# A change to a kernel

A Trainium2 kernel in raw Bass. Each change is traced through the code before it is run; then its result is given, and at the end why.

## The inputs

From the reference program:

~~~python
kernel_name = 'mk_macaron_d1_jaxref_r8_39ad1c'
~~~

The reference program's inputs, by name, type and shape:

~~~text
L0_attn_x: float32 [2, 1024, 128]
L0_attn_Wq: float32 [128, 128]
L0_attn_Wk: float32 [128, 128]
L0_attn_Wv: float32 [128, 128]
L0_attn_Wb: float32 [128, 4]
L0_attn_qc_w: float32 [128, 4]
L0_attn_kc_w: float32 [128, 4]
L0_attn_vc_w: float32 [128, 4]
L0_attn_fir_s: float32 [4, 32, 3]
L0_attn_fir_l: float32 [4, 32, 31]
L0_attn_gW1: float32 [640, 64]
L0_attn_gb1: float32 [64]
L0_attn_gW2: float32 [64, 4]
L0_attn_gb2: float32 [4]
L0_attn_temp: float32 [4]
L0_attn_eps_floor: float32 [4, 4]
L0_attn_onorm_w: float32 [32]
L0_attn_Wo: float32 [128, 128]
L0_ffn_gate_w: float32 [128, 8]
L0_ffn_gate_b: float32 [8]
L0_ffn_w1: float32 [8, 128, 512]
L0_ffn_b1: float32 [8, 512]
L0_ffn_w2: float32 [8, 512, 128]
L0_ffn_b2: float32 [8, 128]
~~~

## The kernel

This version passes the check below. Parts that the changes do not touch are left out, as marked.

~~~python
from contextlib import ExitStack
import concourse.bass as bass
from concourse import mybir
F32 = mybir.dt.float32
I32 = mybir.dt.int32
ALU = mybir.AluOpType
ACT = mybir.ActivationFunctionType
AX = mybir.AxisListType
P = 128
BANK = 512
LN_EPS = 1e-5
class Steps:
    def __init__(self, sem):
        self.sem, self.n = sem, 0
class Chain:
    def __init__(self, eng, steps):
        self.eng, self.steps, self.sem = eng, steps, steps.sem
# ... lines 18 to 24 left out
    def wait(self):
        self.eng.wait_ge(self.sem, self.n)
    def step(self, ins):
        self.link(ins)
        self.wait()
def expert_tiles(cst, mem, banks, NT, NE, F, last, sem, rooms, row0, etile):
    D, FC, MAXT, CAP, NB = P, F // P, NT + NE - 1, NT * P + P, 4
    WIDE = 2 * D + 2
    LOADS = [(0, 1), (1, 1)] + [(g, min(2, MAXT - g)) for g in range(2, MAXT, 2)]
    LOAD_OF = {t: c for c, (g, n) in enumerate(LOADS) for t in range(g, g + n)}
    W1, W2, b2bc, xsort, ident = mem["W1"], mem["W2"], mem["b2bc"], mem["xsort"], cst["ident"]
# ... lines 36 to 42 left out
    def row(t):
        return xs[:, t, D:D + 1].bitcast(I32)
    def load(sp, sorted_rows):
        first_rows = [sp.value_load(row0[0:1, t:t + 1], min_val=0, max_val=NE * CAP) for t in range(2)]
        sorted_rows(sp)
        for c, (g, n) in enumerate(LOADS):
            for t in range(g, g + n):
                r = first_rows[t] if t < 2 else sp.value_load(row0[0:1, t:t + 1], min_val=0, max_val=NE * CAP)
                sp.dma_start(xs[:, t, :], xsort[bass.ds(r, P), :]).then_inc(x_loaded[c], 16)
    def store(gp):
        for t in range(MAXT):
            gp.wait_ge(y_ready, t + 1)
            gp.indirect_dma_start(mem["out"] if last else mem["xnext"], bass.IndirectOffsetOnAxis(row(t), 0), Y[:, t, :], None,
                                  bounds_check=NT * P - 1, oob_is_err=False).then_inc(y_stored, 16)
    def products(pe):
        def turn_rows(t):
# ... lines 59 to 61 left out
            pe.transpose(pX[t % 2][:, 0:P], xs[:, t, 0:D], ident[:]).then_inc(xT_psum, 1)
# ... lines 63 to 70 left out
        def down(t):
            e = pe.value_load(etile[0:1, t:t + 1], min_val=0, max_val=NE - 1)
# ... lines 73 to 75 left out
            for j in range(FC):
                mm = pe.matmul(pY[t % 2][:, 0:D], hT[:, t % 2, j, :], W2[:, bass.ds(e, 1), j, :],
# ... lines 78 to 82 left out
        for t in range(MAXT):
            if t + 2 < MAXT:
                turn_rows(t + 2)
            if t + 1 < MAXT:
                up(t + 1)
            down(t)
    def gelus(act):
# ... lines 90 to 101 left out
        for t in range(MAXT):
            gelu(t)
            if t + 2 < MAXT:
                copy_rows(t + 2)
    def sums(ve):
        experts = {}
        def stage(t):
            experts[t] = ve.value_load(etile[0:1, t:t + 1], min_val=0, max_val=NE - 1)
# ... lines 110 to 112 left out
            ve.tensor_copy(w1s[:, t % NB, :], W1[:, bass.ds(experts[t], 1), :]).then_inc(staged, 1)
        def base_rows(t):
            ve.wait_ge(x_loaded[LOAD_OF[t]], 16 * LOADS[LOAD_OF[t]][1])
            ve.scalar_tensor_tensor(xs[:, t, D + 2:WIDE], b2bc[:, bass.ds(experts[t], 1), :], xs[:, t, D + 1:D + 2],
                                    xs[:, t, D + 2:WIDE], ALU.mult, ALU.add).then_inc(base_ready, 1)
        def take_y(t):
            ve.wait_ge(y_psum, t + 1)
            ve.wait_ge(base_ready, t + 1)
            ve.scalar_tensor_tensor(Y[:, t, :], pY[t % 2][:, 0:D], xs[:, t, D + 1:D + 2],
                                    xs[:, t, D + 2:WIDE], ALU.mult, ALU.add).then_inc(y_ready, 1)
# ... lines 123 to 125 left out
        for t in range(MAXT):
            if t + NB - 1 < MAXT:
                stage(t + NB - 1)
            if t + 1 < MAXT:
# ... lines 130 to 132 left out
        take_y(MAXT - 1)
    return load, store, products, gelus, sums, y_stored
def moe_ffn(nc, cst, mem, banks, NT, NE, F, lead):
    D = P
    FC = F // P
    MAXT = NT + NE - 1
    CAP = NT * P + P
    CT = 4
    NC = NT // CT
    X, xr, b1T, b2bc, a = mem["X"], mem["xr"], mem["b1T"], mem["b2bc"], mem["a"]
    XNT = mem["XNT"]
    xsort = mem["xsort"]
    WIDE = 2 * D + 2
    LASTQ = cst["firT"].shape[2] // 4 - 1
    NB = 4
    ident, before, ones, gw, gb = cst["ident"], cst["before"], cst["ones"], cst["gw"], cst["gb"]
    with ExitStack() as ctx:
        def sb(name, shape, dt=F32):
            return ctx.enter_context(nc.sbuf_tensor(f"{name}_0", shape, dt))
# ... lines 152 to 159 left out
        lg = sb("lg", [P, NT, NE])
        ex = sb("ex", [P, NT, NE])
        pb = sb("pb", [P, NT, NE])
        onehot = sb("onehot", [P, NC, NE, CT])
# ... lines 164 to 166 left out
        base = sb("base", [P, NC + 1, NE])
        slot = sb("slot", [P, NT, NE])
        upto = sb("upto", [P, NC, NE, CT])
        posf = sb("posf", [P, NT])
        pos = sb("pos", [P, NT], I32)
        padrow = sb("padrow", [P, NE], I32)
        zero = sb("zero", [P, NE])
# ... lines 174 to 177 left out
        skip = sb("skip", [P, NE])
        past = sb("past", [P, MAXT, NE])
        jump = sb("jump", [P, MAXT, NE])
        eoff = sb("eoff", [P, MAXT])
        etile = sb("etile", [P, MAXT], I32)
# ... lines 183 to 189 stand in the diff
        Y = sb("Y", [P, MAXT, D])
        var_ready, std_ready, b1_ready = sem("var_ready"), sem("std_ready"), sem("b1_ready")
        xn_ready = sem("xn_ready")
        xnT_psum, xnT_ready = sem("xnT_psum"), sem("xnT_ready")
        gate_done = sem("gate_done")
        shifted, exp_done = sem("shifted"), sem("exp_done")
# ... lines 196 to 199 left out
        pads_in = sem("pads_in")
        row0_ready, etile_ready = sem("row0_ready"), sem("etile_ready")
        scattered = sem("scattered")
        pad_made = sem("pad_made")
        run_load, run_store, run_products, run_gelus, run_sums, y_stored = \
            expert_tiles(cst, mem, banks, NT, NE, F, False, sem, (xs, xT, w1s, hT, Y), row0, etile)
        pT, pGate, pRank = banks[0:2], (banks[2], banks[5]), banks[3:5]
        mv = mem["mv"]
        def tiles(c):
            return slice(c * CT, (c + 1) * CT)
        def chosen(c):
            return onehot[:, c, :, :].rearrange("p e t -> p t e")
        def store_pads(eng, experts):
            eng.wait_ge(pad_made, 1)
# ... lines 214 to 220 stand in the diff
                lead["load_x"](sp)
                sp.dma_start(W1[:, :, 0:F], a["L0_ffn_w1"].rearrange("e d f -> d e f")).then_inc(weights_in, 16)
                sp.dma_start(W2[:], a["L0_ffn_w2"].rearrange("e (j f) d -> f e j d", f=P)).then_inc(weights_in, 16)
                sp.wait_ge(pad_made, 1)
                lead["store_pad"](sp, pad)
                store_pads(sp, range(0, NE, 2))
                sp.wait_ge(row0_ready, 1)
                def sorted_rows(sp):
                    sp.wait_ge(scattered, 16 * NT)
                    sp.wait_ge(pads_in, 16 * NE)
                    sp.wait_ge(mem["pad_stored"], 16)
                run_load(sp, sorted_rows)
                lead["load_attn"](sp)
                sp.wait_ge(y_stored, 16 * MAXT)
                xnext = mem["xnext"].rearrange("(t p) d -> p t d", p=P)
                for c in range(NC):
                    sp.dma_start(X[:, tiles(c), :], xnext[:, tiles(c), :]).then_inc(mem["x_back"][c], 16)
# ... lines 238 to 245 stand in the diff
                for c in range(NC):
                    gp.wait_ge(pos_ready, c + 1)
# ... lines 248 to 253 stand in the diff
            def _(pe):
                def turn(c):
                    for t in range(c * CT, (c + 1) * CT):
                        pe.wait_ge(xn_ready, t + 1)
                        if t % CT == 0 and c >= 2:
                            pe.wait_ge(xnT_ready, c - 1)
                        tr = pe.transpose(pT[c % 2][:, t % CT * P:(t % CT + 1) * P], xr[:, t, 0:D], ident[:])
                    tr.then_inc(xnT_psum, 1)
                def logits(c):
                    pe.wait_ge(xnT_ready, c + 1)
                    if c >= 2:
                        pe.wait_ge(shifted, c - 1)
                    for t in range(c * CT, (c + 1) * CT):
                        mm = pe.matmul(pGate[c % 2][:, t % CT * NE:(t % CT + 1) * NE], XNT[:, t * P:(t + 1) * P], gw[:], start=True, stop=True)
                    mm.then_inc(gate_done, 1)
                def ranks(c):
# ... lines 270 to 272 left out
                    pe.matmul(pRank[c % 2][:, 0:CT * NE], before[:], chosen(c), start=True, stop=False, skip_group_check=True)
                    pe.wait_ge(upto_ready, c + 1)
                    pe.matmul(pRank[c % 2][:, NE:(CT + 1) * NE], ones[:], upto[:, c, :, :].rearrange("p e t -> p t e"),
# ... lines 276 to 290 left out
                lead["turn_bias"](pe)
                lead["taps"](pe, 0, 3)
# ... lines 293 to 295 left out
                lead["products"](pe)
            @block.scalar
            def _(act):
                lead["scalar"](act)
# ... lines 300 to 305 left out
                def exp(c):
                    act.wait_ge(shifted, c + 1)
                    act.activation(ex[:, tiles(c), :], lg[:, tiles(c), :], ACT.Exp).then_inc(exp_done, 1)
# ... lines 309 to 321 left out
                lead["take_bias"](act)
                act.wait_ge(mem["bias_ready"], 3)
                act.activation(W1[:, :, F:F + FC], b1T[:], ACT.Copy).then_inc(b1_ready, 1)
                lead["take_taps"](act, 0, 3)
                run_gelus(act)
                lead["take_products"](act)
                act.wait_ge(var_ready, NC + 1)
                act.activation(rstd[:], vare[:], ACT.Sqrt).then_inc(std_ready, 1)
                lead["take_taps"](act, LASTQ, LASTQ + 1)
            @block.vector
            def _(ve):
                ch = Chain(ve, cst["dve_steps"])
                def variance(c):
                    moments(ve, X, mem, ch, c * CT, (c + 1) * CT, mem["x_in"])
                    ve.tensor_scalar(vare[:, tiles(c)], mv[:, tiles(c), 1], LN_EPS, None, ALU.add).then_inc(var_ready, 1)
                def normalise(c):
                    ve.wait_ge(std_ready, c + 1)
                    ch.step(ve.reciprocal(rstd[:, tiles(c)], rstd[:, tiles(c)]))
                    for t in range(c * CT, (c + 1) * CT):
                        ve.tensor_scalar(xr[:, t, 0:D], X[:, t, :], mv[:, t, 0:1], rstd[:, t:t + 1],
                                         ALU.subtract, ALU.mult).then_inc(xn_ready, 1)
                def ebc(ap):
                    return ap.unsqueeze(2).to_broadcast([P, CT, NE])
                def shift(c):
                    ve.wait_ge(gate_done, c + 1)
                    if c == 0:
                        ve.wait_ge(mem["small_in"], 64)
                        ve.wait_ge(mem["consts"], 3)
                    ch.step(ve.tensor_tensor(lg[:, tiles(c), :], pGate[c % 2][:, 0:CT * NE].rearrange("p (t e) -> p t e", e=NE),
                                             gb[:].unsqueeze(1).to_broadcast([P, CT, NE]), ALU.add))
# ... lines 352 to 366 stand in the diff
                def place(c):
                    ve.wait_ge(ranks_done, c + 1)
                    ve.wait_ge(ranks_read, c + 1)
                    ve.wait_ge(onehot_ready, c + 1)
                    part = slot[:, tiles(c), :]
                    ch.step(ve.tensor_tensor(part, pRank[c % 2][:, 0:CT * NE].rearrange("p (t e) -> p t e", e=NE),
                                             base[:, c, :].unsqueeze(1).to_broadcast([P, CT, NE]), ALU.add))
                    ve.tensor_tensor(base[:, c + 1, :], pRank[c % 2][:, CT * NE:(CT + 1) * NE], base[:, c, :], ALU.add).then_inc(ranks_read, 1)
                    ch.step(ve.tensor_tensor(part, part, chosen(c), ALU.mult))
                    ch.step(ve.tensor_reduce(posf[:, tiles(c)], part, AX.X, ALU.add))
                    ve.tensor_copy(pos[:, tiles(c)], posf[:, tiles(c)]).then_inc(pos_ready, 1)
                ve.memset(zero[:], 0.0)
# ... lines 379 to 400 stand in the diff
                ch.step(ve.tensor_tensor(cnt[:], base[:, NC, :], base[:, 0, :], ALU.subtract))
                ch.step(ve.tensor_tensor(over[:], cnt[:].unsqueeze(2).to_broadcast([P, NE, NT]),
                                         cst["tilestart"][:, 0:NT].unsqueeze(1).to_broadcast([P, NE, NT]), ALU.is_gt))
                ch.step(ve.tensor_reduce(ntile[:], over[:], AX.X, ALU.add))
                ve.tensor_scalar(skip[:], ntile[:], -float(P), float(CAP), ALU.mult, ALU.add)
                ch.step(ve.tensor_tensor_scan(tend[:], ntile[:], zero[:], 0.0, ALU.add, ALU.add))
                ch.step(ve.tensor_tensor(past[:], cst["tileno"][:].unsqueeze(2).to_broadcast([P, MAXT, NE]),
                                         tend[:].unsqueeze(1).to_broadcast([P, MAXT, NE]), ALU.is_ge))
                ch.step(ve.tensor_tensor(jump[:], past[:], skip[:].unsqueeze(1).to_broadcast([P, MAXT, NE]), ALU.mult))
                ch.step(ve.tensor_reduce(row0f[:], jump[:], AX.X, ALU.add))
                ch.step(ve.tensor_tensor(row0f[:], row0f[:], cst["tilestart"][:], ALU.add))
                ch.step(ve.tensor_scalar(row0f[:], row0f[:], float(NE * CAP), None, ALU.min))
                ve.tensor_copy(row0[:], row0f[:]).then_inc(row0_ready, 1)
                ch.step(ve.tensor_reduce(eoff[:], past[:], AX.X, ALU.add))
                ch.step(ve.tensor_scalar(eoff[:], eoff[:], float(NE - 1), None, ALU.min))
                ve.tensor_copy(etile[:], eoff[:]).then_inc(etile_ready, 1)
# ... lines 417 to 421 left out
                lead["finish"](ve)
# ... lines 423 to 427 left out
def moments(ve, X, mem, ch, first, end, arrived=None):
# ... lines 429 to 438 left out
    NT, NG, TB = B * L // P, B * L // BANK, 4
# ... lines 440 to 445 left out
        def sb(name, shape, dt=F32):
            return ctx.enter_context(nc.sbuf_tensor(f"a_{name}", shape, dt))
# ... lines 448 to 472 left out
        def tiles(c):
            return slice(c * TB, (c + 1) * TB)
# ... lines 475 to 670 left out
def attn_delta(nc, cst, mem, banks, B, L, NH):
    C = 32
    NT, TB, DK = B * L // P, 4, P // NH
    CT = P // C
# ... lines 675 to 685 left out
    with ExitStack() as ctx:
        def sb(name, shape, dt=F32):
            return ctx.enter_context(nc.sbuf_tensor(f"d_{name}", shape, dt))
# ... lines 689 to 744 left out
        with nc.Block() as block:
# ... lines 746 to 949 left out
            def _(gp):
# ... lines 951 to 957 left out
                for k in range(f.shape[1]):
                    for b in range(B):
                        lag = f.shape[1] - 1 - k
                        src, coef = line(VP[:, b, PAD - lag:PAD - lag + L]), f[:, k:k + 1].unsqueeze(2).to_broadcast([P, L // P, P])
# ... lines 962 to 969 left out
                gp.tensor_tensor(VB[:].rearrange("p t (h d) -> p (t h) d", h=NH), V[:].rearrange("p t (h d) -> p (t h) d", h=NH),
                                 mem["beta"][:].rearrange("p t h -> p (t h)").unsqueeze(2).to_broadcast([P, NT * NH, DK]), ALU.mult).then_inc(pool_made, 1)
# ... lines 972 to 986 left out
            def _(ve):
                ch = Chain(ve, cst["dve_steps"])
                def stacked(ap):
                    return ap.unsqueeze(1).to_broadcast([P, TB * CT, C])
# ... lines 991 to 1004 left out
                def v_max(c):
                    part = slice(c * TB, (c + 1) * TB)
                    ve.tensor_reduce(mem["ST"][:, part, 1, 3, :], V[:, part, :].rearrange("p t (h d) -> p t h d", h=NH), AX.X, ALU.max)
                def v_squares(c):
                    part = slice(c * TB, (c + 1) * TB)
                    ve.wait_ge(pool_made, SQUARES + c // 2 + 1)
                    ve.tensor_reduce(mem["ms"][:, part, 3, :], VSQ[:, c % 2 * TB:(c % 2 + 1) * TB, :].rearrange("p t (h d) -> p t h d", h=NH),
# ... lines 1012 to 1020 left out
                for i in range(STEPS):
# ... lines 1022 to 1024 left out
                    mask = cst["quarter"][:, i // NG, :].rearrange("p (a n) -> p a n", n=C).unsqueeze(1).to_broadcast([P, TB * NH, CT, C])
# ... lines 1026 to 1036 left out
                def mask_scores(g, pair):
                    if g == NG - 1 and pair == 0:
                        ve.wait_ge(tt_psum, STEPS + NG)
                    for h in range(2 * pair, 2 * pair + 2):
                        n = g * NH + h
                        ve.wait_ge(m_psum, n + 1)
                        ve.tensor_tensor(M[g].rearrange("p (t h) c -> p t h c", h=NH)[:, :, h, :], banks[4 + n % 2][:].rearrange("p (t c) -> p t c", c=P),
                                         cst["mmask"][:].unsqueeze(1).to_broadcast([P, TB, P]), ALU.mult).then_inc(m_ready, 1)
# ... lines 1045 to 1064 left out
                def subtract(b, n):
                    c, tile = n % CT, b * TH + n // CT
# ... lines 1067 to 1077 left out
                def short_stats(c):
                    part = slice(c * TB, (c + 1) * TB)
                    for dst, src, op in ((mem["ST"][:, part, 1, 0, :], FSt, ALU.max), (mem["ms"][:, part, 0, :], SQF, ALU.add)):
                        ve.tensor_reduce(dst, src[:, part, :].rearrange("p t (h d) -> p t h d", h=NH), AX.X, op)
# ... lines 1082 to 1084 left out
                for g in range(NG):
# ... lines 1086 to 1088 left out
                    ve.tensor_tensor(DEL[:, g * TB:(g + 1) * TB, :].rearrange("p t (h d) -> p (t h) d", h=NH),
                                     banks[4 + g][:].rearrange("p (r d) -> p r d", d=DK),
                                     rnq[:, g * TB:(g + 1) * TB, :].rearrange("p t h -> p (t h)").unsqueeze(2).to_broadcast([P, TB * NH, DK]), ALU.mult)
def attn_mix(nc, cst, mem, banks, B, L, NH, route):
    NT, NG, TB, DK = B * L // P, B * L // BANK, 4, P // NH
    NB, NP = 4, NH // 2
# ... lines 1095 to 1099 left out
    D, NE, MAXT, CAP, xsort = P, route["NE"], route["MAXT"], route["CAP"], mem["xsort"]
    W1, W2, pad, padrow, base, row0, etile = (route[n] for n in ("W1", "W2", "pad", "padrow", "base", "row0", "etile"))
    F, FC = W2.shape[2] * P, W2.shape[2]
    with ExitStack() as ctx:
        def sb(name, shape, dt=F32):
            return ctx.enter_context(nc.sbuf_tensor(f"m_{name}", shape, dt))
# ... lines 1106 to 1113 left out
        lg = sb("lg", [P, NT, NH, NB])
        mx = sb("mx", [P, NT, NH])
        ex = sb("ex", [P, NT, NH, NB])
        MIX = XN
        part1, part2, part3 = (sb(f"part{k}", [P, TB, P]) for k in (1, 2, 3))
# ... lines 1119 to 1123 left out
        rlg, rex, pb = (sb(n, [P, NT, NE]) for n in ("rlg", "rex", "pb"))
# ... lines 1125 to 1127 left out
        pos = route["pos"]
        zero, cnt, ntile, tend, skip = (sb(n, [P, NE]) for n in ("zero", "cnt", "ntile", "tend", "skip"))
        over = sb("over", [P, NE, NT])
        past, jump = sb("past", [P, MAXT, NE]), sb("jump", [P, MAXT, NE])
        eoff, row0f = sb("eoff", [P, MAXT]), sb("row0f", [P, MAXT])
# ... lines 1133 to 1138 left out
        shifted, exp_done = sem("shifted"), sem("exp_done")
# ... lines 1140 to 1146 left out
        choice_psum, choice_shifted, choice_exp = sem("choice_psum"), sem("choice_shifted"), sem("choice_exp")
        onehot_ready, upto_ready = sem("onehot_ready"), sem("upto_ready")
        ranks_done, ranks_read = sem("ranks_done"), sem("ranks_read")
        pos_ready, padrow_ready, pad_made = sem("pos_ready"), sem("padrow_ready"), sem("pad_made")
        weights_in, scattered, pads_in = sem("weights_in"), sem("scattered"), sem("pads_in")
        row0_ready, etile_ready, b1_ready = sem("row0_ready"), sem("etile_ready"), sem("b1_ready")
        run_load, run_store, run_products, run_gelus, run_sums, y_stored = \
            expert_tiles(cst, mem, banks, NT, NE, F, True, sem, route["rooms"], row0, etile)
# ... lines 1155 to 1160 left out
        def tiles(c):
            return slice(c * TB, (c + 1) * TB)
        def cols(c):
            return slice(c * BANK, (c + 1) * BANK)
        def chosen(c):
            return onehot[:, c, :, :].rearrange("p e t -> p t e")
        def store_pads(eng, experts):
            eng.wait_ge(pad_made, 1)
# ... lines 1169 to 1175 stand in the diff
                sp.dma_start(W1[:, :, 0:F], mem["a"]["L0_ffn_w1"].rearrange("e d f -> d e f")).then_inc(weights_in, 16)
                sp.dma_start(W2[:], mem["a"]["L0_ffn_w2"].rearrange("e (j f) d -> f e j d", f=P)).then_inc(weights_in, 16)
                store_pads(sp, range(0, NE, 2))
                def sorted_rows(sp):
                    sp.wait_ge(scattered, 16 * NT)
                    sp.wait_ge(pads_in, 16 * NE)
                sp.wait_ge(row0_ready, 1)
                run_load(sp, sorted_rows)
                sp.wait_ge(y_stored, 16 * MAXT)
            @block.tensor
            def _(pe):
# ... lines 1187 to 1247 left out
                def turn_normalised(c):
# ... lines 1249 to 1251 left out
                    else:
                        pe.wait_ge(choice_shifted, c)
# ... lines 1254 to 1322 left out
            def _(act):
# ... lines 1324 to 1341 left out
                def exp(c):
                    act.wait_ge(shifted, c + 1)
                    act.activation(ex[:, tiles(c), :, :], lg[:, tiles(c), :, :], ACT.Exp).then_inc(exp_done, 1)
# ... lines 1345 to 1373 left out
                def choice(c):
                    act.wait_ge(choice_shifted, c + 1)
                    act.activation(rex[:, tiles(c), :], rlg[:, tiles(c), :], ACT.Exp).then_inc(choice_exp, 1)
# ... lines 1377 to 1435 left out
            def weight(c, br):
                return ex[:, tiles(c), :, :].rearrange("p t h b -> p (t h) b")[:, :, br:br + 1].to_broadcast([P, TB * NH, DK])
            @block.gpsimd
            def _(gp):
                for c in range(NG):
                    if c >= 2:
# ... lines 1442 to 1449 stand in the diff
                    gp.wait_ge(x_copied, c + 1)
                    gp.wait_ge(xn_ready, c + 1 if c < NG - 1 else NG + 1)
                    for t in range(c * TB, (c + 1) * TB):
                        gp.indirect_dma_start(xsort, bass.IndirectOffsetOnAxis(pos[:, t:t + 1], 0),
                                              xr[:, t, :], None).then_inc(scattered, 16)
                run_store(gp)
            @block.vector
            def _(ve):
# ... lines 1458 to 1466 left out
                def by_row(ap):
                    return ap.unsqueeze(2).to_broadcast(flat)
                def logits(c):
                    l = lg[:, tiles(c), :, :].rearrange("p t h b -> p (t h) b")
                    m = mx[:, tiles(c), :].rearrange("p t h -> p (t h)")
                    ve.wait_ge(logit_psum, c + 1)
                    ve.tensor_tensor(l, logit_bank[:, 0:TB * NH * NB].rearrange("p (r b) -> p r b", b=NB),
                                     cst["gb2"][:].unsqueeze(1).to_broadcast(flat), ALU.add).then_inc(logit_read, 1)
                    ve.wait_ge(logit_read, c + 1)
                    ch.step(ve.tensor_tensor(lg[:, tiles(c), :, :], lg[:, tiles(c), :, :],
                                             cst["rtemp"][:].unsqueeze(1).unsqueeze(3).to_broadcast([P, TB, NH, NB]), ALU.mult))
                    ch.step(ve.tensor_reduce(m, l, AX.X, ALU.max))
                    ve.tensor_tensor(l, l, by_row(m), ALU.subtract).then_inc(shifted, 1)
                def weights(c):
                    e = ex[:, tiles(c), :, :].rearrange("p t h b -> p (t h) b")
                    m = mx[:, tiles(c), :].rearrange("p t h -> p (t h)")
                    ve.wait_ge(exp_done, c + 1)
                    ch.step(ve.tensor_reduce(m, e, AX.X, ALU.add))
                    fl = lg[:, tiles(c), :, :]
                    ch.step(ve.tensor_tensor(fl, cst["floor"][:].unsqueeze(1).to_broadcast([P, TB, NH, NB]),
                                             mx[:, tiles(c), :].unsqueeze(3).to_broadcast([P, TB, NH, NB]), ALU.mult))
                    ve.tensor_tensor(e, e, fl.rearrange("p t h b -> p (t h) b"), ALU.max).then_inc(weights_ready, 1)
                def products(c):
                    ve.wait_ge(weights_ready, c + 1)
                    m = mx[:, tiles(c), :].rearrange("p t h -> p (t h)")
                    ch.link(ve.tensor_reduce(m, ex[:, tiles(c), :, :].rearrange("p t h b -> p (t h) b"), AX.X, ALU.add))
                    ve.tensor_tensor(h4(MIX[:, tiles(c), :]), h4(FSt[:, tiles(c), :]), ex[:, tiles(c), :, 0:1].to_broadcast([P, TB, NH, DK]), ALU.mult)
                    for br, src, part in ((1, FLt, part1), (2, DEL, part2), (3, V, part3)):
                        pr = ve.tensor_tensor(h3(part[:]), h3(src[:, tiles(c), :]), weight(c, br), ALU.mult)
# ... lines 1496 to 1508 left out
                def normalise(c):
                    ve.wait_ge(ro_ready, c + 1)
                    ve.wait_ge(mix_ready, c + 1)
                    o = ro[:, tiles(c), :].rearrange("p t h -> p (t h)")
                    ch.step(ve.reciprocal(o, o))
                    M = MIX[:, tiles(c), :]
                    ve.tensor_tensor(h4(M), h4(M), ro[:, tiles(c), :].unsqueeze(3).to_broadcast([P, TB, NH, DK]), ALU.mult).then_inc(o_ready, 1)
# ... lines 1516 to 1528 left out
                def ebc(ap):
                    return ap.unsqueeze(2).to_broadcast([P, TB, NE])
                def shift(c):
                    ve.wait_ge(choice_psum, c + 1)
                    ch.step(ve.tensor_tensor(rlg[:, tiles(c), :], xn_bank[:, 0:TB * NE].rearrange("p (t e) -> p t e", e=NE),
                                             cst["gb"][:].unsqueeze(1).to_broadcast([P, TB, NE]), ALU.add))
# ... lines 1535 to 1549 stand in the diff
                def place(c):
                    ve.wait_ge(ranks_done, c + 1)
                    ve.wait_ge(ranks_read, c + 1)
                    ve.wait_ge(onehot_ready, c + 1)
                    part = slot[:, tiles(c), :]
                    ch.step(ve.tensor_tensor(part, rank_bank[:, 0:TB * NE].rearrange("p (t e) -> p t e", e=NE),
                                             base[:, c, :].unsqueeze(1).to_broadcast([P, TB, NE]), ALU.add))
                    ve.tensor_tensor(base[:, c + 1, :], rank_bank[:, TB * NE:(TB + 1) * NE], base[:, c, :], ALU.add).then_inc(ranks_read, 1)
                    ch.step(ve.tensor_tensor(part, part, chosen(c), ALU.mult))
                    if c == NG - 1:
                        ve.wait_ge(ranks_read, NG + 1)
                        ve.tensor_copy(padrow[:], base[:, NG, :]).then_inc(padrow_ready, 1)
                    ch.step(ve.tensor_reduce(posf[:, tiles(c)], part, AX.X, ALU.add))
                    ve.tensor_copy(pos[:, tiles(c)], posf[:, tiles(c)]).then_inc(pos_ready, 1)
                ve.memset(zero[:], 0.0)
# ... lines 1565 to 1570 left out
                products(0)
# ... lines 1572 to 1574 left out
                normalise(0)
                weights(1)
                products(1)
                sums(1)
                variance(0)
                mean_square(1)
                scale(0)
                logits(2)
                normalise(1)
# ... lines 1584 to 1593 stand in the diff
                normalise(2)
# ... lines 1595 to 1604 stand in the diff
                variance(3)
                shift(2)
# ... lines 1607 to 1615 stand in the diff
                                         cst["tilestart"][:, 0:NT].unsqueeze(1).to_broadcast([P, NE, NT]), ALU.is_gt))
                ch.step(ve.tensor_reduce(ntile[:], over[:], AX.X, ALU.add))
                ve.tensor_scalar(skip[:], ntile[:], -float(P), float(CAP), ALU.mult, ALU.add)
                ch.step(ve.tensor_tensor_scan(tend[:], ntile[:], zero[:], 0.0, ALU.add, ALU.add))
                ch.step(ve.tensor_tensor(past[:], cst["tileno"][:].unsqueeze(2).to_broadcast([P, MAXT, NE]),
                                         tend[:].unsqueeze(1).to_broadcast([P, MAXT, NE]), ALU.is_ge))
                ch.step(ve.tensor_tensor(jump[:], past[:], skip[:].unsqueeze(1).to_broadcast([P, MAXT, NE]), ALU.mult))
                ch.step(ve.tensor_reduce(row0f[:], jump[:], AX.X, ALU.add))
                ch.step(ve.tensor_tensor(row0f[:], row0f[:], cst["tilestart"][:], ALU.add))
                ch.step(ve.tensor_scalar(row0f[:], row0f[:], float(NE * CAP), None, ALU.min))
                ve.tensor_copy(row0[:], row0f[:]).then_inc(row0_ready, 1)
                ch.step(ve.tensor_reduce(eoff[:], past[:], AX.X, ALU.add))
                ch.step(ve.tensor_scalar(eoff[:], eoff[:], float(NE - 1), None, ALU.min))
                ve.tensor_copy(etile[:], eoff[:]).then_inc(etile_ready, 1)
# ... lines 1630 to 1633 left out
def attn_consts(nc, stack, cst, a, banks, NH, bias_ready):
    C, DK, NB, NP = 32, P // NH, 4, NH // 2
    HID = P
    U_ = a["L0_attn_gW1"].shape[1]
    def sb(name, shape, dt=F32):
        return stack.enter_context(nc.sbuf_tensor(f"c_{name}", shape, dt))
# ... lines 1640 to 1654 left out
    zeroed, loaded, step, masks, ps = sem("zeroed"), sem("loaded"), sem("step"), sem("masks"), sem("ps")
    wbr = cst["wbr"]
    NLOAD = [0]
    def load(sp):
        def ld(dst, src):
            sp.dma_start(dst, src).then_inc(loaded, 16)
# ... lines 1661 to 1676 left out
        sp.wait_ge(zeroed, 6)
# ... lines 1678 to 1685 left out
    def make_masks(gp):
        n = [0]
        def sel_(dst, src, op, base, pattern, cm, last=False):
            gp.wait_ge(step, n[0])
            gp.affine_select(out=dst, in_=src, compare_op=op, fill=0.0, base=base, pattern=pattern,
# ... lines 1691 to 1734 left out
    def taps(pe, first, end):
# ... lines 1736 to 1748 left out
    def take_taps(act, first, end):
# ... lines 1750 to 1756 left out
    def zero(gp):
        for z in (wm, wr, wx, wbr, cst["w2bd"]):
            gp.memset(z[:], 0.0).then_inc(zeroed, 1)
    def finish(ve):
        ch = Chain(ve, cst["dve_steps"])
# ... lines 1762 to 1771 left out
    def products(pe):
# ... lines 1773 to 1787 left out
        taps(pe, 3, SPAN // 4)
    def take_products(act):
# ... lines 1790 to 1797 left out
        take_taps(act, 3, SPAN // 4 - 1)
    return load, zero, make_masks, make_slide, products, take_products, finish, clear_taps, load_taps, taps, take_taps
def program(nc, a):
    x, out = a["L0_attn_x"], a["out"]
    B, L, D = x.shape
    NT = B * L // P
    NE, _, F = a["L0_ffn_w1"].shape
    FC = F // P
    MAXT = NT + NE - 1
    NH = a["L0_attn_Wb"].shape[1]
    with ExitStack() as ctx:
        def sb(name, shape, dt=F32):
            return ctx.enter_context(nc.sbuf_tensor(name, shape, dt))
# ... lines 1811 to 1813 left out
        WIDE, CAP = 2 * D + 2, NT * P + P
        xr = sb("xr", [P, NT, WIDE])
        X = xr[:, :, D + 2:WIDE]
        XN = xr[:, :, 0:D]
        XNT = sb("XNT", [P, NT * P])
        b1T = sb("b1T", [P, NE, FC])
        b2bc = sb("b2bc", [P, NE, D])
        cst = {
# ... lines 1822 to 1824 left out
            "falling": sb("falling", [P, NE]), "tilestart": sb("tilestart", [P, MAXT]), "tileno": sb("tileno", [P, MAXT]),
# ... lines 1826 to 1834 left out
        xsort = nc.dram_tensor("xsort", (NE * CAP + P, WIDE), F32, kind="Internal").ap()
        xnext = nc.dram_tensor("xnext", (NT * P, D), F32, kind="Internal").ap()
        ST, ms = sb("ST", [P, NT, 2, 4, NH]), sb("ms", [P, NT, 4, NH])
        mem = {"ST": ST, "ms": ms, "beta": sb("beta", [P, NT, NH]), "rnq": sb("rnq", [P, NT, NH]), "QSQ": XN, "rstd": sb("rstd", [P, NT]), "stats": sb("stats", [P, NT, 6]), "mv": sb("mv", [P, NT, 2]), "X": X, "xr": xr, "XN": XN, "XNT": XNT, "b1T": b1T, "b2bc": b2bc, "a": a,
               "xsort": xsort, "xnext": xnext}
        big = sb("big", [P, 5 * NT * P])
        W1N, W2N = NE * (F + FC), NE * F
# ... lines 1842 to 1849 stand in the diff
        small_in, pool_step, consts, bias_psum = (sem(n) for n in ("small_in", "pool_step", "consts", "bias_psum"))
        x_in, x_back = ([sem(f"{n}{c}") for c in range(4)] for n in ("x_in", "x_back"))
        pad_stored = sem("pad_stored")
        mem["pad_stored"], mem["numbered"], mem["bias_ready"] = pad_stored, sem("numbered"), sem("bias_ready")
        start = ctx.enter_context(ExitStack())
        b2rows = start.enter_context(nc.sbuf_tensor("b2rows", [NE, D], F32))
        b1rows = start.enter_context(nc.sbuf_tensor("b1rows", [NE * FC, P], F32))
        load, zero, make_masks, make_slide, products, take_products, finish, clear_taps, load_taps, taps, take_taps = \
            attn_consts(nc, start, cst, a, banks, NH, mem["bias_ready"])
        mem["out"] = out.rearrange("b l d -> (b l) d")
        mem["x_in"], mem["x_back"], mem["small_in"], mem["consts"] = x_in, x_back, small_in, consts
        def load_x(sp):
# ... lines 1862 to 1868 stand in the diff
            act.dma_start(b1rows[:], a["L0_ffn_b1"].rearrange("e (j f) -> (e j) f", f=P)).then_inc(small_in, 16)
            act.dma_start(b2rows[:], a["L0_ffn_b2"]).then_inc(small_in, 16)
            load_taps(act)
        def take_bias(act):
            act.wait_ge(bias_psum, 1)
            act.activation(b1T[:].rearrange("p e j -> p (e j)"), banks[2][:, 0:NE * FC], ACT.Copy).then_inc(mem["bias_ready"], 1)
            act.wait_ge(bias_psum, 2)
            for k in range(2):
                act.activation(b2bc[:, 4 * k:4 * k + 4, :], banks[6 + k][:].rearrange("p (e d) -> p e d", d=D), ACT.Copy).then_inc(mem["bias_ready"], 1)
        def lead_gpsimd(gp):
# ... lines 1879 to 1881 left out
            gp.iota(cst["falling"][:], [[-1, NE]], base=NE, channel_multiplier=0, allow_small_or_imprecise_dtypes=True)
            gp.iota(cst["tilestart"][:], [[P, MAXT]], base=0, channel_multiplier=0, allow_small_or_imprecise_dtypes=True)
            gp.memset(cst["going"][:, :, 0:1], 0.0)
            gp.memset(cst["going"][:, :, 1:4], 1.0)
            gp.iota(cst["tileno"][:], [[1, MAXT]], base=0, channel_multiplier=0, allow_small_or_imprecise_dtypes=True).then_inc(consts, 1)
            gp.wait_ge(pool_step, 2)
            gp.affine_select(out=cst["ident"][:], in_=cst["ident"][:], compare_op=ALU.not_equal, fill=1.0,
                             base=0, pattern=[[-1, P]], channel_multiplier=1).then_inc(consts, 1)
            gp.affine_select(out=cst["before"][:], in_=cst["ones"][:], compare_op=ALU.is_gt, fill=0.0,
                             base=0, pattern=[[1, P]], channel_multiplier=-1).then_inc(consts, 1)
# ... lines 1892 to 1898 stand in the diff
                mm = pe.matmul(banks[6 + e // 4][:, e % 4 * D:(e % 4 + 1) * D], cst["ident"][0:NE, e:e + 1].to_broadcast([NE, P]), b2rows[:],
# ... lines 1900 to 1906 stand in the diff
            PAD = 32
            VPN, TN = B * (PAD + L), NT * P
            room = attn.enter_context(nc.sbuf_tensor("room", [P, VPN + 5 * TN], F32))
            mem["VP"] = room[:, 0:VPN].rearrange("p (b l) -> p b l", b=B)
            mem["FS"] = room[:, VPN:VPN + TN].rearrange("p (b l) -> p b l", b=B)
# ... lines 1912 to 1914 left out
            at, rooms = 0, []
            for n, dims in ((MAXT * WIDE, dict(t=MAXT)), (MAXT * P, dict(t=MAXT)), (MAXT * D, dict(t=MAXT))):
                rooms.append(room[:, at:at + n].rearrange("p (t c) -> p t c", **dims))
                at += n
# ... lines 1919 to 1922 left out
            route["rooms"] = rooms
            for k, name in enumerate(("QT", "KT", "KBT", "K", "KB")):
                home = big[:, k * NT * P:(k + 1) * NT * P]
# ... lines 1926 to 1928 left out
            attn_mix(nc, cst, mem, banks, B, L, NH, route)
# ... lines 1930 to 1947 left out
~~~

## The check

Each version is built for the chip and then run in the instruction-level simulator with its race detector on. The run must end, and the outputs must be finite and agree with the reference within bounds. A version can fail by a data race, a semaphore race, a deadlock, NaN or inf, wrong values, a read of memory that it has not written, or a refusal by the build. The simulator fills memory that was never written with NaN and refuses most reads of bytes that still belong to an earlier tile.

## Change 1, to the kernel above

~~~diff
--- before.py
+++ after.py
@@ -183,7 +183,7 @@
         row0f = sb("row0f", [P, MAXT])
         row0 = sb("row0", [P, MAXT], I32)
         xs = sb("xs", [P, MAXT, WIDE])
-        pad = sb("pad", [P, WIDE])
+        pad = sb("pad", [P, D + 1])
         xT = sb("xT", [P, MAXT, P])
         w1s = sb("w1s", [P, NB, F + FC])
         hT = sb("hT", [P, 2, FC, P])
@@ -214,7 +214,7 @@
             eng.wait_ge(padrow_ready, 1)
             for e in experts:
                 r = eng.value_load(padrow[0:1, e:e + 1], min_val=0, max_val=NE * CAP - P)
-                eng.dma_start(xsort[bass.ds(r, P), :], pad[:]).then_inc(pads_in, 16)
+                eng.dma_start(xsort[bass.ds(r, P), 0:D + 1], pad[:]).then_inc(pads_in, 16)
         with nc.Block() as block:
             @block.sync
             def _(sp):
@@ -238,8 +238,7 @@
             @block.gpsimd
             def _(gp):
                 gp.memset(pad[:, 0:D], 0.0)
-                gp.memset(pad[:, D:D + 1].bitcast(I32), NT * P)
-                gp.memset(pad[:, D + 1:WIDE], 0.0).then_inc(pad_made, 1)
+                gp.memset(pad[:, D:D + 1].bitcast(I32), NT * P).then_inc(pad_made, 1)
                 lead["gpsimd"](gp)
                 gp.iota(base[:, 0, :], [[CAP, NE]], base=0, channel_multiplier=0, allow_small_or_imprecise_dtypes=True).then_inc(ranks_read, 1)
                 gp.wait_ge(mem["numbered"], 1)
@@ -248,6 +247,7 @@
                     for t in range(c * CT, (c + 1) * CT):
                         gp.indirect_dma_start(xsort, bass.IndirectOffsetOnAxis(pos[:, t:t + 1], 0),
                                               xr[:, t, :], None).then_inc(scattered, 16)
+                lead["zero"](gp)
                 lead["make_masks"](gp)
                 run_store(gp)
             @block.tensor
@@ -352,15 +352,17 @@
                     ch.step(ve.tensor_reduce(mx[:, tiles(c)], lg[:, tiles(c), :], AX.X, ALU.max))
                     ve.tensor_tensor(lg[:, tiles(c), :], lg[:, tiles(c), :], ebc(mx[:, tiles(c)]), ALU.subtract).then_inc(shifted, 1)
                 def choose(c):
-                    ve.wait_ge(exp_done, c + 1)
+                    ve.wait_ge(shifted, c + 1)
                     part = pb[:, tiles(c), :]
-                    ch.step(ve.scalar_tensor_tensor(part, ex[:, tiles(c), :], 1.0, cst["falling"][:].unsqueeze(1).to_broadcast([P, CT, NE]),
+                    ch.step(ve.scalar_tensor_tensor(part, lg[:, tiles(c), :], 0.0, cst["falling"][:].unsqueeze(1).to_broadcast([P, CT, NE]),
                                                     ALU.is_ge, ALU.mult))
                     ch.step(ve.tensor_reduce(first[:, tiles(c)], part, AX.X, ALU.max))
                     ve.tensor_tensor(chosen(c), part, ebc(first[:, tiles(c)]), ALU.is_equal).then_inc(onehot_ready, 1)
                     ve.wait_ge(onehot_ready, c + 1)
                     ve.tensor_tensor_scan(upto[:, c, :, :].rearrange("p e t -> p (e t)"), cst["going"][:].rearrange("p e t -> p (e t)"),
                                           onehot[:, c, :, :].rearrange("p e t -> p (e t)"), 0.0, ALU.mult, ALU.add).then_inc(upto_ready, 1)
+                def share(c):
+                    ve.wait_ge(exp_done, c + 1)
                     ch.step(ve.tensor_reduce(den[:, tiles(c)], ex[:, tiles(c), :], AX.X, ALU.add))
                     ch.step(ve.reciprocal(den[:, tiles(c)], den[:, tiles(c)]))
                     ve.tensor_scalar(xr[:, tiles(c), D + 1], den[:, tiles(c)], 0.5, None, ALU.mult)
@@ -379,22 +381,26 @@
                 variance(0)
                 normalise(0)
                 variance(1)
+                normalise(1)
                 shift(0)
-                normalise(1)
                 choose(0)
+                share(0)
+                place(0)
                 variance(2)
-                place(0)
                 shift(1)
+                choose(1)
                 normalise(2)
-                choose(1)
+                share(1)
+                place(1)
                 variance(3)
-                place(1)
+                normalise(3)
                 shift(2)
-                normalise(3)
                 choose(2)
+                share(2)
                 place(2)
                 shift(3)
                 choose(3)
+                share(3)
                 place(3)
                 ve.wait_ge(ranks_read, NC + 1)
                 ve.tensor_copy(padrow[:], base[:, NC, :]).then_inc(padrow_ready, 1)
@@ -1169,7 +1175,7 @@
             eng.wait_ge(padrow_ready, 1)
             for e in experts:
                 r = eng.value_load(padrow[0:1, e:e + 1], min_val=0, max_val=NE * CAP - P)
-                eng.dma_start(xsort[bass.ds(r, P), :], pad[:]).then_inc(pads_in, 16)
+                eng.dma_start(xsort[bass.ds(r, P), 0:D + 1], pad[:]).then_inc(pads_in, 16)
         with nc.Block() as block:
             @block.sync
             def _(sp):
@@ -1442,8 +1448,7 @@
                         gp.wait_ge(dsq_read, c - 1)
                     gp.tensor_tensor(DSQ[:, c % 2, :, :], DEL[:, tiles(c), :], DEL[:, tiles(c), :], ALU.mult).then_inc(dsq_ready, 1)
                 gp.memset(pad[:, 0:D], 0.0)
-                gp.memset(pad[:, D:D + 1].bitcast(I32), NT * P)
-                gp.memset(pad[:, D + 1:2 * D + 2], 0.0).then_inc(pad_made, 1)
+                gp.memset(pad[:, D:D + 1].bitcast(I32), NT * P).then_inc(pad_made, 1)
                 gp.iota(base[:, 0, :], [[CAP, NE]], base=0, channel_multiplier=0, allow_small_or_imprecise_dtypes=True).then_inc(ranks_read, 1)
                 for c in range(NG):
                     gp.wait_ge(pos_ready, c + 1)
@@ -1535,15 +1540,17 @@
                     ch.step(ve.tensor_reduce(rmx[:, tiles(c)], rlg[:, tiles(c), :], AX.X, ALU.max))
                     ve.tensor_tensor(rlg[:, tiles(c), :], rlg[:, tiles(c), :], ebc(rmx[:, tiles(c)]), ALU.subtract).then_inc(choice_shifted, 1)
                 def choose(c):
-                    ve.wait_ge(choice_exp, c + 1)
+                    ve.wait_ge(choice_shifted, c + 1)
                     part = pb[:, tiles(c), :]
-                    ch.step(ve.scalar_tensor_tensor(part, rex[:, tiles(c), :], 1.0, cst["falling"][:].unsqueeze(1).to_broadcast([P, TB, NE]),
+                    ch.step(ve.scalar_tensor_tensor(part, rlg[:, tiles(c), :], 0.0, cst["falling"][:].unsqueeze(1).to_broadcast([P, TB, NE]),
                                                     ALU.is_ge, ALU.mult))
                     ch.step(ve.tensor_reduce(first[:, tiles(c)], part, AX.X, ALU.max))
                     ve.tensor_tensor(chosen(c), part, ebc(first[:, tiles(c)]), ALU.is_equal).then_inc(onehot_ready, 1)
                     ve.wait_ge(onehot_ready, c + 1)
                     ve.tensor_tensor_scan(upto[:, c, :, :].rearrange("p e t -> p (e t)"), cst["going"][:].rearrange("p e t -> p (e t)"),
                                           onehot[:, c, :, :].rearrange("p e t -> p (e t)"), 0.0, ALU.mult, ALU.add).then_inc(upto_ready, 1)
+                def share(c):
+                    ve.wait_ge(choice_exp, c + 1)
                     ch.step(ve.tensor_reduce(den[:, tiles(c)], rex[:, tiles(c), :], AX.X, ALU.add))
                     ch.step(ve.reciprocal(den[:, tiles(c)], den[:, tiles(c)]))
                     ve.tensor_scalar(xr[:, tiles(c), D + 1], den[:, tiles(c)], 0.5, None, ALU.mult)
@@ -1584,10 +1591,11 @@
                 weights(2)
                 products(2)
                 shift(0)
+                choose(0)
                 sums(2)
-                choose(0)
                 variance(1)
                 mean_square(2)
+                share(0)
                 place(0)
                 scale(1)
                 logits(3)
@@ -1595,10 +1603,11 @@
                 weights(3)
                 products(3)
                 shift(1)
+                choose(1)
                 sums(3)
-                choose(1)
                 variance(2)
                 mean_square(3)
+                share(1)
                 place(1)
                 scale(2)
                 normalise(3)
@@ -1607,9 +1616,11 @@
                 scale(3)
                 normalise_rest(3)
                 choose(2)
+                share(2)
                 place(2)
                 shift(3)
                 choose(3)
+                share(3)
                 place(3)
                 ch.step(ve.tensor_tensor(cnt[:], base[:, NG, :], base[:, 0, :], ALU.subtract))
                 ch.step(ve.tensor_tensor(over[:], cnt[:].unsqueeze(2).to_broadcast([P, NE, NT]),
@@ -1842,8 +1853,8 @@
         mem["W1"] = big[:, 0:W1N].rearrange("p (e f) -> p e f", e=NE)
         mem["W2"] = big[:, W1N:W1N + W2N].rearrange("p (e j d) -> p e j d", e=NE, j=FC)
         route, at = {"NE": NE, "MAXT": MAXT, "CAP": CAP, "W1": mem["W1"], "W2": mem["W2"]}, W1N + W2N
-        for name, n in (("pad", WIDE), ("base", 5 * NE), ("padrow", NE), ("row0", MAXT), ("etile", MAXT), ("pos", NT)):
-            route[name] = big[:, at:at + n] if n in (WIDE, 5 * NE) else big[:, at:at + n].bitcast(I32)
+        for name, n in (("pad", D + 1), ("base", 5 * NE), ("padrow", NE), ("row0", MAXT), ("etile", MAXT), ("pos", NT)):
+            route[name] = big[:, at:at + n] if name in ("pad", "base") else big[:, at:at + n].bitcast(I32)
             at += n
         route["base"] = route["base"].rearrange("p (c e) -> p c e", e=NE)
         mem["route"] = route
@@ -1862,7 +1873,7 @@
             for c in range(4):
                 sp.dma_start(X[:, 4 * c:4 * c + 4, :], x.rearrange("b (n p) d -> p (b n) d", p=P)[:, 4 * c:4 * c + 4, :]).then_inc(x_in[c], 16)
         def store_pad(sp, pad):
-            sp.dma_start(xsort[NE * CAP:NE * CAP + P, :], pad[:]).then_inc(pad_stored, 16)
+            sp.dma_start(xsort[NE * CAP:NE * CAP + P, 0:D + 1], pad[:]).then_inc(pad_stored, 16)
         def lead_scalar(act):
             act.dma_start(cst["gw"][:], a["L0_ffn_gate_w"]).then_inc(small_in, 16)
             act.dma_start(cst["gb"][:], a["L0_ffn_gate_b"].partition_broadcast(P)).then_inc(small_in, 16)
@@ -1892,7 +1903,6 @@
             gp.iota(xr[:, :, D].bitcast(I32), [[P, NT]], base=0, channel_multiplier=1).then_inc(mem["numbered"], 1)
             gp.wait_ge(consts, 3)
             make_slide(gp)
-            zero(gp)
         def turn_bias(pe):
             pe.transpose(banks[2][:, 0:NE * FC], b1rows[:], cst["ident"][0:NE * FC, 0:NE * FC]).then_inc(bias_psum, 1)
             for e in range(NE):
@@ -1900,7 +1910,7 @@
                                start=True, stop=True)
             mm.then_inc(bias_psum, 1)
         lead = {"load_x": load_x, "store_pad": store_pad, "load_attn": load, "scalar": lead_scalar, "take_bias": take_bias, "gpsimd": lead_gpsimd, "turn_bias": turn_bias,
-                "make_masks": make_masks, "taps": taps, "take_taps": take_taps, "products": products, "take_products": take_products, "finish": finish}
+                "make_masks": make_masks, "zero": zero, "taps": taps, "take_taps": take_taps, "products": products, "take_products": take_products, "finish": finish}
         done = moe_ffn(nc, cst, mem, banks, NT, NE, F, lead)
         start.close()
         with ExitStack() as attn:
~~~

### Trace

1. The diff, in order.
- `pad` in `moe_ffn` shrinks from WIDE = 258 to D+1 = 129 columns.
- `store_pads` writes `xsort[..., 0:D + 1]`.
- The third pad memset goes. `pad_made` moves to the memset of column D.
- `lead["zero"](gp)` now runs after the scatters, before `make_masks`.
- `choose` reads `lg` >= 0.0 under `shifted` instead of `ex` >= 1.0 under `exp_done`. Its tail becomes `share`.
- The vector order of normalise, shift, choose, share and place changes.
- `attn_mix` gets the same pad, `choose` and `share` edits, with `rlg`, `choice_shifted` and `choice_exp`.
- The route packing in `big` uses D+1 for pad and selects by name.
- `store_pad` is narrowed. `zero(gp)` leaves `lead_gpsimd` and is entered in `lead`.

2. Pad shapes. Source `pad[:]` is [128, 129] and destination `xsort[bass.ds(r, P), 0:D + 1]` is [128, 129]; `store_pad` likewise. The memsets cover 0..127 and 128, so all of pad is written before `pad_made` reaches 1. The earlier memset carries no increment of its own. Both memsets run on the same GpSimd lanes, and each core takes its own 16 partitions in turn, so the second's completion stands for both. The shapes agree.

3. Route packing. `route["pad"]` gets `big[:, at:at+129]`, then base 5*NE, then the int32 views. Under the old test `n in (WIDE, 5 * NE)` a width of 129 would have been bitcast; the name test keeps pad and base float. Every offset is a whole number of 4-byte words, and the total shrinks. Legal.

4. Is `choose` ordered after its operand? `shift(c)` ends in `tensor_tensor(lg ... subtract).then_inc(shifted, 1)`, and `choose(c)` waits for `shifted` >= c+1. The scalar engine's `exp(c)` also only reads `lg`, so the two reads do not conflict. The maximum element gives exactly lg - max = 0, so `is_ge 0.0` yields 1 there and 0 elsewhere. Values slightly below the maximum, whose exp rounds to 1, are now excluded; that is at most a near-tie, where the raw maximum is chosen. `falling` and `going` are written before `consts` reaches 3, which `shift(0)` awaits. In layer 2 `choice_shifted` plays the same part for `rlg`. Ordered.

5. Does `share` still precede its consumer? It waits for `exp_done` (or `choice_exp`) >= c+1, reads `ex`, and writes `xr[:, tiles(c), D + 1]`. `place(c)` follows on the same queue and ends in `pos_ready`, for which gpsimd waits before scattering. In every sequence share(c) stands before place(c): 0, 1, 2 and 3 in both layers. Between the column's write and `pos_ready` stand several `ch.step` waits, so the vector queue has passed the write. No scatter can take an unwritten column D+1.

6. Vector order in `moe_ffn`. Could a cycle arise?
- place(0) was already before shift(1) and normalise(2); it still is.
- place(1) was already before shift(2) and normalise(3); it still is.
- choose(1) now comes before normalise(2) but needs only shift(1).
- normalise(1) now comes before shift(0), and normalise(3) before shift(2). normalise(3) waits for `std_ready` >= 4, from the scalar queue. If that queue held exp(2) ahead of the fourth Sqrt, it would wait for `shifted` 3, which is now behind normalise(3). Likewise exp(0) ahead of the second Sqrt would lock with normalise(1). The scalar order (lines 309 to 321) is left out, so this stays open and supports no finding.

7. Layer 2 order. choose(0) moves ahead of sums(2), and choose(1) ahead of sums(3). Each follows its shift and waits for nothing later. share(0) waits for `choice_exp` later than the old choose did, so every exp wait is delayed rather than advanced. No cycle on the printed lines.

8. `zero` moved. It adds 5 to `zeroed`, and sp's load waits for `zeroed` 6; the sixth increment is in an omitted line. sp reaches `load_attn` after `run_load`, which awaits `scattered`. gpsimd issues the scatters, then `zero`, then `make_masks`, then `run_store`. sp awaits `y_stored` only after the load, so gpsimd is not blocked by sp here. Whether the early `taps(pe, 0, 3)` or `take_taps` touch `wm`, `wr` or `wx` is in omitted lines; nothing is claimed.

9. Who now writes columns D+1..257 of the pad rows of `xsort`? `xsort` is an Internal DRAM tensor of NE*CAP + P rows. Scatters write full rows of `xr`, only at the slots of real tokens. The pad DMAs wrote all 258 columns before; now they write 0..128. For expert e with n tokens, rows e*CAP+n .. e*CAP+n+127 have columns 129..257 unwritten. Rows NE*CAP..NE*CAP+127 are reached only by `store_pad`, which is narrowed too.

10. Who reads them? `sp.dma_start(xs[:, t, :], xsort[bass.ds(r, P), :])` reads all 258 columns. With n = 200, the second tile reads rows 128..255, of which 200..255 are pads. With NT = 16 and NE = 8 (b2bc is filled in two groups of four experts), MAXT = 23. Experts hold 2048 tokens; if every count were a multiple of 128 only 16 tiles would be used and the other 7 would read the tail at NE*CAP. Otherwise some tile is partial. Either way, unwritten DRAM is read in layer 1 for any routing, since 23 tiles hold 2944 rows against 2048 tokens.

11. Is the content consumed? `base_rows` computes b2bc * `xs[:, t, D + 1:D + 2]` + `xs[:, t, D + 2:WIDE]` on all 128 partitions. Pad partitions therefore take NaN in the scalar and the addend. `take_y` multiplies and adds again, so the Y rows are NaN. The PE sees only columns 0..127, which pads zero, so NaN does not cross partitions through the matmul. `store` uses `row(t)` = NT*P = 2048 with `bounds_check=NT * P - 1` = 2047 and `oob_is_err=False`, so those NaN rows are dropped. The final output would be clean.

12. Does dropping them close the matter? It protects the output, but not the DMA read nor the vector reads. The check counts a read of unwritten memory as a failure by itself. Layer 2 may find old layer-1 rows in some places, but the tail rows remain unwritten there.

13. Weighing. The read of `xsort` columns 129..257 in layer 1 is certain on every schedule and every routing, and is met at `run_load`, before the vector engine makes NaN from it. The possible lock in step 6 rests on unseen lines. Should the simulator judge only output values, the bounds check would let this version through. The forecast is a failure by a read of never-written DRAM, with NaN on the way as the same fault seen one step later.

Verdict before the run: it reads memory that it has not written, or goes out of bounds (chance of passing: 40 in 100).

### Result

The version produced NaN or inf.

~~~text
NonfiniteError: xsort has 3354 nan elements, 10.15625%
~~~

## Trying a fix

Steps 9 and 10 found it. The message's 3354 NaN elements are 26 × 129: columns 129..257 of 26 pad rows, within the 128 × 258 `xsort` tile that `load` reads (3354 / 33024 = 10.15625%). Real-token rows need every column, so all pad writes must supply them too.

~~~diff
--- before.py
+++ after.py
@@ -184,5 +184,5 @@
         row0 = sb("row0", [P, MAXT], I32)
         xs = sb("xs", [P, MAXT, WIDE])
-        pad = sb("pad", [P, D + 1])
+        pad = sb("pad", [P, WIDE])
         xT = sb("xT", [P, MAXT, P])
         w1s = sb("w1s", [P, NB, F + FC])
@@ -215,5 +215,5 @@
             for e in experts:
                 r = eng.value_load(padrow[0:1, e:e + 1], min_val=0, max_val=NE * CAP - P)
-                eng.dma_start(xsort[bass.ds(r, P), 0:D + 1], pad[:]).then_inc(pads_in, 16)
+                eng.dma_start(xsort[bass.ds(r, P), :], pad[:]).then_inc(pads_in, 16)
         with nc.Block() as block:
             @block.sync
@@ -239,5 +239,6 @@
             def _(gp):
                 gp.memset(pad[:, 0:D], 0.0)
-                gp.memset(pad[:, D:D + 1].bitcast(I32), NT * P).then_inc(pad_made, 1)
+                gp.memset(pad[:, D:D + 1].bitcast(I32), NT * P)
+                gp.memset(pad[:, D + 1:WIDE], 0.0).then_inc(pad_made, 1)
                 lead["gpsimd"](gp)
                 gp.iota(base[:, 0, :], [[CAP, NE]], base=0, channel_multiplier=0, allow_small_or_imprecise_dtypes=True).then_inc(ranks_read, 1)
@@ -1176,5 +1177,5 @@
             for e in experts:
                 r = eng.value_load(padrow[0:1, e:e + 1], min_val=0, max_val=NE * CAP - P)
-                eng.dma_start(xsort[bass.ds(r, P), 0:D + 1], pad[:]).then_inc(pads_in, 16)
+                eng.dma_start(xsort[bass.ds(r, P), :], pad[:]).then_inc(pads_in, 16)
         with nc.Block() as block:
             @block.sync
@@ -1449,5 +1450,6 @@
                     gp.tensor_tensor(DSQ[:, c % 2, :, :], DEL[:, tiles(c), :], DEL[:, tiles(c), :], ALU.mult).then_inc(dsq_ready, 1)
                 gp.memset(pad[:, 0:D], 0.0)
-                gp.memset(pad[:, D:D + 1].bitcast(I32), NT * P).then_inc(pad_made, 1)
+                gp.memset(pad[:, D:D + 1].bitcast(I32), NT * P)
+                gp.memset(pad[:, D + 1:2 * D + 2], 0.0).then_inc(pad_made, 1)
                 gp.iota(base[:, 0, :], [[CAP, NE]], base=0, channel_multiplier=0, allow_small_or_imprecise_dtypes=True).then_inc(ranks_read, 1)
                 for c in range(NG):
@@ -1854,5 +1856,5 @@
         mem["W2"] = big[:, W1N:W1N + W2N].rearrange("p (e j d) -> p e j d", e=NE, j=FC)
         route, at = {"NE": NE, "MAXT": MAXT, "CAP": CAP, "W1": mem["W1"], "W2": mem["W2"]}, W1N + W2N
-        for name, n in (("pad", D + 1), ("base", 5 * NE), ("padrow", NE), ("row0", MAXT), ("etile", MAXT), ("pos", NT)):
+        for name, n in (("pad", WIDE), ("base", 5 * NE), ("padrow", NE), ("row0", MAXT), ("etile", MAXT), ("pos", NT)):
             route[name] = big[:, at:at + n] if name in ("pad", "base") else big[:, at:at + n].bitcast(I32)
             at += n
@@ -1874,5 +1876,5 @@
                 sp.dma_start(X[:, 4 * c:4 * c + 4, :], x.rearrange("b (n p) d -> p (b n) d", p=P)[:, 4 * c:4 * c + 4, :]).then_inc(x_in[c], 16)
         def store_pad(sp, pad):
-            sp.dma_start(xsort[NE * CAP:NE * CAP + P, 0:D + 1], pad[:]).then_inc(pad_stored, 16)
+            sp.dma_start(xsort[NE * CAP:NE * CAP + P, :], pad[:]).then_inc(pad_stored, 16)
         def lead_scalar(act):
             act.dma_start(cst["gw"][:], a["L0_ffn_gate_w"]).then_inc(small_in, 16)
~~~

Both layers' pad rows and the tail rows receive all 258 columns again, and `pad_made` follows the last memset, so `load` meets no unwritten column. The space in `big` returns to the size that passed before. The early choice, `share`, the vector order and the moved `zero` stay. Reaching the first load shows that layer 1 routing does not lock; the layer 2 order and the left-out uses of `zeroed` remain a modest risk. Chance of passing: 86 in 100.

The patched version passed the check.

The pass confirms that full-width pad and tail stores remove the NaN; the patched version was not run on a chip. This cures the fault: the load meets only written bytes. It gives up the narrowed pad in both layers and keeps early `choose`, `share`, the new vector order and the later `zero`. The layer 2 stores and the tail store were not tested alone. The tries need no correction.

## Why change 1 failed

The check's rule decides: never-written memory holds NaN. Before the change, full-row scatters and full-row pad and tail stores together wrote every column of every loaded row.

On a chip (not run) the code suggests no harm. Stale bytes reach only `base_rows` and `take_y`, which work row by row; the transpose takes `xs[:, t, 0:D]`. Pad rows carry index 2048, above `bounds_check=NT * P - 1`, and are dropped. Likely only the checker objects.

The trace in hindsight. The forecast named the right fault, but the run reports it as NaN rather than as a read of unwritten memory. Steps 9 and 10 decided it, and step 11 correctly followed the columns to rows that the store drops.

Step 13 is false in "NaN on the way as the same fault seen one step later": the message names `xsort` itself, so the NaN was counted in the DMA's own source.

Step 6's lock and step 8's `zero` move rested on left-out lines. The patched version keeps the new vector order and the moved `zero` and passes, so the simulator finds no deadlock or misordering there. It also keeps `choose` on `lg` and `rlg`, which supports steps 4, 5 and 7. Step 12's point about layer 2 was not reached, since by step 10 layer 1 already loads unwritten columns under any routing.

To carry over. When a padding store is narrowed, compare its columns with every load of those rows: a load that takes in never-written DRAM columns fails this check even where a bounds check later drops the rows.
